# A change to a kernel

A Trainium2 kernel in raw Bass. Each change is traced through the code before it is run; then its result is given, and at the end why.

## The inputs

The reference program's inputs, by name, type and shape:

~~~text
L0_attn_x: float32 [8, 1024, 256]
L0_attn_Wq: float32 [256, 256]
L0_attn_bq: float32 [256]
L0_attn_Wk: float32 [256, 256]
L0_attn_bk: float32 [256]
L0_attn_Wv: float32 [256, 256]
L0_attn_bv: float32 [256]
L0_attn_Wo: float32 [256, 256]
L0_attn_bo: float32 [256]
L0_attn_g1: float32 [256]
L0_attn_b1: float32 [256]
L0_attn_W1: float32 [256, 1024]
L0_attn_c1: float32 [1024]
L0_attn_W2: float32 [1024, 256]
L0_attn_c2: float32 [256]
L0_attn_g2: float32 [256]
L0_attn_b2: float32 [256]
L0_ffn_gate_w: float32 [8, 256]
L0_ffn_expert_w: float32 [8, 256, 256]
~~~

## The kernel

This version passes the check below. Parts that the changes do not touch are left out, as marked.

~~~python
from contextlib import ExitStack
import concourse.bass as bass
from concourse import mybir
from concourse.alu_op_type import AluOpType as ALU
ACT = mybir.ActivationFunctionType
F32 = mybir.dt.float32
F16 = mybir.dt.float16
BF16 = mybir.dt.bfloat16
AX = mybir.AxisListType
P = 128
W = 64
HD = 16
WS = 16.0
KONE = 256.0
NEG = -1.0e30
# ... lines 16 to 21 stand in the diff
        self.sem, self.per, self.credit = sem, per, credit
    def at(self, b, k):
        return b * self.per + (k + self.credit)
def build(nc, x, Wq, bq_c, Wk, bk_c, Wv, bv, Wo, bo, g1_c, b1, W1, c1_c, W2, c2, g2, b2, gateT, expT, b1_c, out):
    NB, S, D = x.shape
    F = W1.shape[1]
    E = gateT.shape[1]
    H = D // HD
    T = S // P
    DC = D // P
    FC = F // P
    HALF = S // 2
    TH = T // 2
    G = H // 4
# ... lines 36 to 47 stand in the diff
            return ctx.enter_context(nc.sbuf_tensor(name, shape, dt))
        def count(name, per, credit=0):
            return Count(ctx.enter_context(nc.semaphore(name)), per, credit)
        ident = sb("ident", [P, P], F32)
        mask = sb("mask", [P, 3, WIN], BF16)
        ones16 = sb("ones16", [P, P], F16)
# ... lines 54 to 58 left out
        ex_h, ex_l = sb("ex_h", [P, DC, E, D], F16), sb("ex_l", [P, DC, E, D], F16)
        dg_h, dg_l = sb("dg_h", [P, DC, P], F16), sb("dg_l", [P, DC, P], F16)
        rowb = sb("rowb", [P, D], F16)
        bqk = sb("bqk", [P, 4], F32)
        cols = sb("cols", [P, 2, DC], F32)
# ... lines 64 to 69 stand in the diff
        xnbo = sb("xnbo", [P, T, D], F32)
        res_r = sb("res_r", [P, T, D], F32)
        tr_h, tr_l = sb("tr_h", [P, DC, S], F16), sb("tr_l", [P, DC, S], F16)
        pool1 = sb("pool1", [P, 2, 4, S], F16)
        pool0 = sb("pool0", [P, 2, 8, HALF], F16)
        pool2 = sb("pool2", [P, 3 * 4 * QW], F32)
        q_s = sb("q_s", [P, H, S + 2 * W], F16)
        k_s = sb("k_s", [P, H // 2, S + 2 * W], F16)
        v_a = sb("v_a", [P, T, H, VW], F32)
        m_sb = sb("m_sb", [P, H, T], F32)
        mT = sb("mT", [4 * T, G, P], F16)
# ... lines 81 to 86 stand in the diff
        mv = sb("mv", [P, 3, T, 2], F32)
# ... lines 88 to 94 stand in the diff
        oT = pool0[:, :, :, :].rearrange("p a c t -> p (a c t)").bitcast(F32).rearrange("p (g t) -> p g t", g=G)
        prob = pool2[:, :].rearrange("p (s h q) -> p s h q", s=3, h=4)
# ... lines 97 to 103 stand in the diff
        SB, TB, OB, MB = bank[0:2], bank[2:4], bank[4:6], bank[6:8]
        QB = TB + MB
        wa_in, wb_in = count("wa_in", 0), count("wb_in", 0)
        prep_hi = count("prep_hi", 0)
        prep = count("prep", 0)
        pprep = count("pprep", 0)
        prep_mm = count("prep_mm", 0)
        x_in = count("x_in", 16)
        bn0, ag0, ve0, rs0, nm0 = (count(n, k) for n, k in (("bn0", T), ("ag0", T), ("ve0", 1), ("rs0", 1), ("nm0", 1)))
        xn_rdy = count("xn_rdy", T)
        xT_ps, xT_h, xT_l = count("xT_ps", 4), count("xT_h", 4), count("xT_l", 4)
# ... lines 115 to 122 stand in the diff
        res_st, res_in, out_st = count("res_st", 16), count("res_in", 16), count("out_st", 16, credit=1)
        S_ps, mx = count("S_ps", 2 * STEPS), count("mx", 2 * STEPS)
        mT_ps, mT_ev, mrow = count("mT_ps", G), count("mT_ev", G), count("mrow", 32 * G)
        mx_st = count("mx_st", 16 * G)
        ST_ps, ex_done, masked, pv = (count(n, k) for n, k in (("ST_ps", 2 * STEPS), ("exp_done", 2 * STEPS), ("masked", 2 * STEPS), ("pv", STEPS)))
# ... lines 128 to 131 left out
        u_ps, gel, g_hi, g_lo = (count(n, 2 * FC) for n in ("u_ps", "gel", "g_hi", "g_lo"))
        f_ps, bn2, ag2, ve2, rs2, f1 = (count(n, T) for n in ("f_ps", "bn2", "ag2", "ve2", "rs2", "f1"))
        f2 = count("f2", T, credit=1)
        passed = ctx.enter_context(nc.semaphore("passed"))
# ... lines 136 to 145 left out
        def _(sp):
# ... lines 147 to 155 left out
            def load_weights_b():
                for dst, src in (
# ... lines 158 to 162 left out
                    (rows[:, 0], c2.partition_broadcast(P)), (rows[:, 1], b1.partition_broadcast(P)),
                ):
                    sp.dma_start(dst, src).then_inc(wb_in.sem, 16)
# ... lines 166 to 171 stand in the diff
                    for half, (src, done) in enumerate(((qk_h, qk_hi), (qk_l, qk_lo))):
                        sp.wait_ge(done.sem, done.at(b, 4 * qk + 4))
                        sp.dma_start(pair_dram[half, 2 * qk:2 * qk + 2].rearrange("o p s -> p o s"),
                                     src[:, 2 * qk:2 * qk + 2, :]).then_inc(pair_st.sem, 16)
                    sp.wait_ge(pair_st.sem, pair_st.at(b, 32 * (qk + 1)))
                    for a in range(2):
                        for slot in range(3):
# ... lines 179 to 182 left out
                            sp.dma_start(dst, src).then_inc(stack.sem, 16)
                for a in range(2):
# ... lines 185 to 192 stand in the diff
                sp.wait_ge(out_st.sem, out_st.at(b, 0))
                sp.dma_start(res_r[:, :, :], res_dram[b]).then_inc(res_in.sem, 16)
            def max_rows(b, g):
                sp.wait_ge(mT_ev.sem, mT_ev.at(b, g + 1))
                sp.dma_start(max_dram[g].rearrange("h (t c) -> (h t) c", t=T), mT[:, g, :]).then_inc(mx_st.sem, 16)
                sp.wait_ge(mx_st.sem, mx_st.at(b, 16 * (g + 1)))
                for a in range(2):
                    r = W * a + 3 * HD
                    sp.dma_start(q_s[r:r + 1, 4 * g + a:4 * g + 4:2, W:W + S],
                                 max_dram[g:g + 1, a::2, :]).then_inc(mrow.sem, 16)
            def store_out(b):
                sp.wait_ge(f2.sem, f2.at(b, T))
                sp.dma_start(out_v[b], res_r[:, :, :]).then_inc(out_st.sem, 16)
            def turn(b, last):
                max_rows(b, 1)
                if not last:
                    load_x(b + 1)
                load_res(b)
# ... lines 211 to 227 stand in the diff
            turn(NB - 1, True)
            sp.wait_ge(out_st.sem, out_st.at(NB - 1, 16))
        @block.gpsimd
        def _(pool):
            done = 0
            def step(ins):
                nonlocal done
                ins.then_inc(pprep.sem, 1)
                done += 1
                pool.wait_ge(pprep.sem, done)
# ... lines 238 to 245 left out
            step(nc.gpsimd.memset(ident[:, :], 0.0))
            step(nc.gpsimd.memset(neghalf[:, :], -0.5))
            step(nc.gpsimd.affine_select(out=ident[:, :], in_=ident[:, :], compare_op=ALU.not_equal, fill=1.0,
                                         base=0, pattern=[[-1, P]], channel_multiplier=1))
            rstd(0, 0, ve0, rs0)
# ... lines 251 to 256 stand in the diff
            step(nc.gpsimd.memset(mask[:, :, :], 0.0))
            step(nc.gpsimd.memset(ones16[:, :], 1.0))
            step(nc.gpsimd.memset(rowb[:, :], 0.0))
            for r in (3 * HD, W + 3 * HD):
                q = r - HD
                step(nc.gpsimd.affine_select(out=k_s[q:q + 32, :, :], in_=k_s[q:q + 32, :, :], compare_op=ALU.not_equal,
                                             fill=KONE, base=-HD, pattern=[[0, H // 2], [0, S + 2 * W]],
                                             channel_multiplier=1))
            for a in range(2):
                part = mask[W * a:W * a + W, :, :]
                step(nc.gpsimd.affine_select(out=part, in_=part, compare_op=ALU.is_ge, fill=NEG, base=0,
# ... lines 268 to 273 stand in the diff
            def band(b, k):
                pool.wait_ge(ex_done.sem, ex_done.at(b, 2 * k + 2))
                pool.sem_inc(passed, 1)
                p = prob[:, k % 3, :, 0:2 * W]
                nc.gpsimd.affine_select(out=p, in_=p, compare_op=ALU.is_ge, fill=0.0, base=0,
                                        pattern=[[0, 4], [1, 2 * W]], channel_multiplier=-1).then_inc(masked.sem, 1)
                p = prob[:, k % 3, :, 2 * W:QW]
                nc.gpsimd.affine_select(out=p, in_=p, compare_op=ALU.is_ge, fill=0.0, base=0,
                                        pattern=[[0, 4], [-1, 2 * W]], channel_multiplier=1).then_inc(masked.sem, 1)
            def residual(b):
                pool.wait_ge(xn_rdy.sem, xn_rdy.at(b, T))
                nc.gpsimd.tensor_tensor(x_sb[:, :, :], x_sb[:, :, :], xn[:, :, :], ALU.add).then_inc(res_p.sem, 1)
                pool.wait_ge(res_p.sem, res_p.at(b, 1))
                nc.gpsimd.tensor_tensor(x_sb[:, :, :], x_sb[:, :, :], bc[:, 3:4, :].broadcast_to([P, T, D]),
                                        ALU.add).then_inc(res_p.sem, 1)
            def residual_attn(b, first=False):
                if not first:
# ... lines 291 to 296 stand in the diff
                    if k == 19 and not last:
                        rstd(b + 1, 0, ve0, rs0)
                if not last:
                    residual(b + 1)
# ... lines 301 to 306 stand in the diff
            residual(0)
# ... lines 308 to 313 stand in the diff
        @block.vector
        def _(dve):
            done = 0
            def step(ins, wait=False):
                nonlocal done
                ins.then_inc(prep.sem, 1)
                done += 1
                if wait:
                    dve.wait_ge(prep.sem, done)
# ... lines 323 to 344 left out
            def weights_c(t):
                low(w2_h[:, t], w2_l[:, t], SW2[:, t], 4 * DC + 1)
                c, w = t // TH, F // TH
                f = slice(t % TH * w, t % TH * w + w)
                low(w1_h[:, c, f], w1_l[:, c, f], SW1[:, c, f], 4 * DC + 2 + c)
            def weights_d():
                dve.wait_ge(pprep.sem, N_PPREP)
                step(nc.vector.tensor_tensor(rows[:, 0], rows[:, 0], rows[:, 1], ALU.add), wait=True)
                step(nc.vector.tensor_scalar(rowb[0:1, :], rows[0:1, 0], WS, None, ALU.mult))
                step(nc.vector.tensor_scalar(rows[32:33, 1], rows[32:33, 0], WS, None, ALU.mult), wait=True)
                step(nc.vector.tensor_copy(rowb[32:33, :], rows[32:33, 1]), wait=True)
                step(nc.vector.tensor_tensor(rowb[32:33, :], rows[32:33, 1], rowb[32:33, :], ALU.subtract))
                for c in range(DC):
                    step(nc.vector.tensor_scalar(ftmp[:, c, 0:P], ident[:, :], cols[:, 0, c:c + 1], None, ALU.mult), wait=True)
# ... lines 359 to 366 stand in the diff
                dve.wait_ge(x_in.sem, x_in.at(b, 16))
                for t in range(T):
                    bn(b, 0, t, x_sb[:, t, :], bn0, t)
                dve.wait_ge(bn0.sem, bn0.at(b, T))
                dve.sem_inc(passed, 1)
# ... lines 372 to 374 left out
                nc.vector.tensor_scalar(ve[:, 0, :], mv[:, 0, :, 1], EPS, None, ALU.add).then_inc(ve0.sem, 1)
# ... lines 376 to 384 left out
            def c2_stage(b, first=False):
# ... lines 386 to 401 left out
                nc.vector.tensor_reduce(mx8[:, 0, :], sc[:, :, :], AX.X, ALU.max).then_inc(onehot.sem, 1)
                dve.wait_ge(onehot.sem, onehot.at(b, 1))
                nc.vector.tensor_tensor(oh[:, :, :], sc[:, :, :], mx8[:, 0, :].unsqueeze(2).broadcast_to([P, T, E]),
                                        ALU.is_ge).then_inc(onehot.sem, 1)
                dve.wait_ge(onehot.sem, onehot.at(b, 2))
                iota_b = iota8[:, :].unsqueeze(1).broadcast_to([P, T, E])
                nc.vector.tensor_tensor(oh2[:, :, :], oh[:, :, :], iota_b, ALU.mult).then_inc(onehot.sem, 1)
                dve.wait_ge(onehot.sem, onehot.at(b, 3))
                nc.vector.tensor_reduce(mx8[:, 1, :], oh2[:, :, :], AX.X, ALU.min).then_inc(onehot.sem, 1)
                dve.wait_ge(onehot.sem, onehot.at(b, 4))
# ... lines 412 to 433 stand in the diff
                for pu in range(2):
                    u = 2 * j + pu
                    dve.wait_ge(S_ps.sem, S_ps.at(b, u + 1))
                    dve.sem_inc(passed, 1)
                    for i in range(2):
                        h = 4 * g + 2 * pu + i
                        ins = nc.vector.tensor_tensor_reduce(
# ... lines 441 to 487 left out
            def f_out(b, t):
# ... lines 489 to 492 left out
                nc.vector.scalar_tensor_tensor(out=res_r[:, t, :], in0=ftmp[:, t % 2, :], scalar=rs[:, 2, t:t + 1],
                                               in1=res_r[:, t, :], op0=ALU.mult, op1=ALU.add).then_inc(f2.sem, 1)
            def gelu_low(b, u):
                hf, c = divmod(u, FC)
                dve.wait_ge(g_hi.sem, g_hi.at(b, u + 1))
                nc.vector.tensor_tensor(gL[hf][:, c, :], g32[:, u % 2, :], gH[hf][:, c, :], ALU.subtract).then_inc(g_lo.sem, 1)
            def d_stage(b, last):
                for u in range(4):
                    hf, c = divmod(u, DC)
# ... lines 502 to 513 stand in the diff
                            max_cols(b + 1, 0)
                        maxima(b + 1, T + t)
                    f_out(b, t)
            def turn(b, last):
# ... lines 518 to 524 left out
                if not last:
                    xn_low(b + 1)
                b_stage(b)
                if last:
# ... lines 529 to 535 stand in the diff
            xn_low(0)
# ... lines 537 to 544 stand in the diff
                maxima(0, j)
            with dve.Fori(0, NB - 1) as b:
# ... lines 547 to 549 left out
        def _(act):
            def high(hi, src):
                nc.scalar.activation(hi, src, ACT.Copy, scale=WS).then_inc(prep_hi.sem, 1)
# ... lines 553 to 559 left out
            def weights_b():
# ... lines 561 to 564 left out
                act.wait_ge(prep.sem, N_PREP_W1)
                for c in range(DC):
                    high(w1_h[:, c], SW1[:, c])
            def norm(b, i, src, dst, rdy, tiles=range(T)):
                for t in tiles:
                    nc.scalar.activation(dst[:, t, :], src[:, t, :], ACT.Identity, bias=nm[:, i, t:t + 1],
                                         scale=rs[:, i, t:t + 1]).then_inc(rdy.sem, 1)
            def xn_tile(b, t, first=False):
                if t == 0:
# ... lines 574 to 580 stand in the diff
                act.wait_ge(xT_ps.sem, xT_ps.at(b, u + 1))
                nc.scalar.activation(tr_h[:, c, hf * HALF:hf * HALF + HALF], MB[u % 2][:, :], ACT.Copy).then_inc(xT_h.sem, 1)
            def c2_stage(b):
                for u in range(8):
                    o, hf = divmod(u, 2)
# ... lines 586 to 592 stand in the diff
                    u = 2 * k + pu
                    act.wait_ge(ST_ps.sem, ST_ps.at(b, u + 1))
                    nc.scalar.activation(prob[:, k % 3, 2 * pu:2 * pu + 2, :], TB[u % 2][:, :].rearrange("p (h q) -> p h q", h=2),
                                         ACT.Exp, scale=EXP_SCALE).then_inc(ex_done.sem, 1)
            def heads_out(b, g, hf):
                act.wait_ge(pv.sem, pv.at(b, T * g + (5 if hf == 0 else T)))
                nc.scalar.activation(oT[:, g, hf * HALF:hf * HALF + HALF], OB[hf][:, :], ACT.Copy).then_inc(oT_ev.sem, 1)
# ... lines 600 to 605 left out
            def turn(b, last):
# ... lines 607 to 629 left out
                for u in range(4):
                    hf, c = divmod(u, DC)
                    act.wait_ge(nT_ps.sem, nT_ps.at(b, u + 1))
                    nc.scalar.activation(tr_h[:, c, hf * HALF:hf * HALF + HALF], MB[u % 2][:, :], ACT.Copy).then_inc(nT_h.sem, 1)
                for u in range(2 * FC):
# ... lines 635 to 637 left out
                    act.wait_ge(u_ps.sem, u_ps.at(b, u + 1))
                    if u >= 2:
                        act.wait_ge(g_lo.sem, g_lo.at(b, u - 1))
# ... lines 641 to 646 stand in the diff
            for u in range(4):
# ... lines 648 to 653 stand in the diff
            turn(NB - 1, True)
        @block.tensor
        def _(pe):
            pe.sem_inc(f2.sem, f2.credit)
            def b1_w1():
                pe.wait_ge(wb_in.sem, 16 * N_WB)
                for f in range(FC):
                    for c in range(DC):
                        mm = nc.tensor.matmul(MB[0][:, f:f + 1], SW1[:, c, f * P:f * P + P], cols[:, 1, c:c + 1],
                                              start=(c == 0), stop=(c == DC - 1))
                mm.then_inc(prep_mm.sem, 1)
            def triple(dst, lh, ll, rh, rl, start, stop):
                n = len(lh)
                for c in range(n):
                    nc.tensor.matmul(dst, lh[c], rh[c], start=start and c == 0, stop=False)
                    nc.tensor.matmul(dst, lh[c], rl[c], start=False, stop=False)
                for c in range(n):
                    mm = nc.tensor.matmul(dst, ll[c], rh[c], start=False, stop=stop and c == n - 1)
                return mm
# ... lines 673 to 684 left out
            def c2_stage(b, first):
                for u in range(8):
# ... lines 687 to 693 left out
                    mm = triple(QB[u % 4][:, :], [wqk_h[:, c, f] for c in range(DC)], [wqk_l[:, c, f] for c in range(DC)],
                                [tr_h[:, c, s] for c in range(DC)], [tr_l[:, c, s] for c in range(DC)], True, True)
                    mm.then_inc(qk_ps.sem, 1)
                for t in range(T):
                    if t >= 2:
                        pe.wait_ge(v_ev.sem, v_ev.at(b, 2 * (t - 1)))
                    elif not first:
                        pe.wait_ge(r1.sem, r1.at(b - 1, T))
                    s = slice(t * P, t * P + P)
# ... lines 703 to 723 stand in the diff
                    if not first or u >= 2:
                        pe.wait_ge(mx.sem, mx.at(b, u - 1))
                    for i in range(2):
                        h = 4 * g + 2 * pu + i
                        for bl in range(2):
                            w0 = (2 * t + bl) * W
                            mm = nc.tensor.matmul(SB[u % 2][W * bl:W * bl + W, i * WIN:i * WIN + WIN],
                                                  q_s[:, h, W + w0:2 * W + w0], k_s[:, h // 2, w0:w0 + WIN],
                                                  start=True, stop=True)
                    mm.then_inc(S_ps.sem, 1)
            def max_cols(b, g):
                pe.wait_ge(mx.sem, mx.at(b, 2 * T * (g + 1)))
                nc.tensor.transpose(MB[g % 2][0:4 * T, 0:P], m_sb[:, 4 * g:4 * g + 4, :].rearrange("p h t -> p (h t)"),
# ... lines 737 to 742 stand in the diff
                if u >= 2:
                    pe.wait_ge(ex_done.sem, ex_done.at(b, u - 1))
                for i in range(2):
                    h = 4 * g + 2 * pu + i
                    mm = nc.tensor.matmul(TB[u % 2][:, i * QW:i * QW + QW], k_s[:, h // 2, W + t * P:W + t * P + P],
                                          q_s[:, h, t * P:t * P + QW], start=True, stop=True)
                mm.then_inc(ST_ps.sem, 1)
# ... lines 750 to 772 left out
            def b_stage(b, last):
                for s in range(T + 4):
# ... lines 775 to 787 left out
                    if 2 <= s < T + 2:
# ... lines 789 to 792 left out
                        for c in range(DC):
                            mm = nc.tensor.transpose(TB[t % 2][:, c * P:c * P + P], attn[:, t % 2, c * P:c * P + P], ident[:, :])
                        mm.then_inc(t2_ps.sem, 1)
                    if s >= 4:
# ... lines 797 to 800 left out
                        for c in range(DC):
                            mm = nc.tensor.matmul(OB[t % 2][:, 0:D], aT[:, t % 2, c, :], wo[:, c, :], start=(c == 0), stop=(c == DC - 1))
                        mm.then_inc(wo_ps.sem, 1)
            def w1_unit(b, u, last):
                hf, f = divmod(u, FC)
                pe.wait_ge(nT_l.sem, nT_l.at(b, DC * hf + DC))
# ... lines 807 to 813 stand in the diff
                            [tr_h[:, c, s] for c in range(DC)], [tr_l[:, c, s] for c in range(DC)], True, True)
                mm.then_inc(u_ps.sem, 1)
            def w2_tile(b, t, last):
                hf = t // TH
                pe.wait_ge(g_lo.sem, g_lo.at(b, FC * (hf + 1)))
# ... lines 819 to 828 left out
                mm = triple(dst, [gH[hf][:, f, s] for f in range(FC)], [gL[hf][:, f, s] for f in range(FC)],
                            [w2_h[:, f] for f in range(FC)], [w2_l[:, f] for f in range(FC)], False, True)
                mm.then_inc(f_ps.sem, 1)
            def d_stage(b, last):
                for u in range(4):
                    pe.wait_ge(n1_rdy.sem, n1_rdy.at(b, TH * (u // DC) + TH))
# ... lines 835 to 848 stand in the diff
                        scores(b + 1, T + t)
            def turn(b, last):
# ... lines 851 to 861 left out
                    if k >= LAG:
                        values(b, k - LAG)
# ... lines 864 to 870 stand in the diff
                xn_transposes(0, u, first=True)
            pe.wait_ge(prep.sem, N_PREP_A)
            c2_stage(0, True)
# ... lines 874 to 880 stand in the diff
                    max_cols(0, 0)
                scores(0, j, first=True)
            with pe.Fori(0, NB - 1) as b:
# ... lines 884 to 891 stand in the diff
def kernel(**inputs):
    import numpy as _np
# ... lines 894 to 898 left out
    def add(name, a):
# ... lines 900 to 917 left out
~~~

## The check

Each version is built for the chip and then run in the instruction-level simulator with its race detector on. The run must end, and the outputs must be finite and agree with the reference within bounds. A version can fail by a data race, a semaphore race, a deadlock, NaN or inf, wrong values, a read of memory that it has not written, or a refusal by the build. The simulator fills memory that was never written with NaN and refuses most reads of bytes that still belong to an earlier tile.

## Change 1, to the kernel above

~~~diff
--- before.py
+++ after.py
@@ -16,6 +16,7 @@
 EPS = 1e-5
 LEAD = 16
 MAX_AT = 1
+ROUTE_POS = 9
 LAG = 2
 class Count:
     def __init__(self, sem, per, credit=0):
@@ -36,12 +37,16 @@
     STEPS = G * T
     WIN = 3 * W
     QW = 4 * W
+    NT = T + E - 1
+    RUN = 3
     EXP_SCALE = HD ** -0.5 / (WS * WS)
     VW = 32
     x_v = x.rearrange("b (t p) d -> b p t d", p=P)
     out_v = out.rearrange("b (t p) d -> b p t d", p=P)
     res_dram = nc.dram_tensor("res_dram", (NB, P, T, D), F32, kind="Internal").ap()
     pair_dram = nc.dram_tensor("pair_dram", (2, 4, P, S), F16, kind="Internal").ap()
+    xs_dram = nc.dram_tensor("xs_dram", (NT * P, D), F32, kind="Internal").ap()
+    ys_dram = nc.dram_tensor("ys_dram", (NT * P, D), F32, kind="Internal").ap()
     max_dram = nc.dram_tensor("max_dram", (G, 4, S), F16, kind="Internal").ap()
     with ExitStack() as ctx:
         def sb(name, shape, dt):
@@ -64,6 +69,10 @@
         c1c = sb("c1c", [P, FC], F32)
         bc = sb("bc", [P, 4, D], F32)
         iota8 = sb("iota8", [P, E], F32)
+        before = sb("before", [P, P], F16)
+        upto = sb("upto", [P, E, E], F32)
+        full = sb("full", [P, E], F32)
+        tile_no = sb("tile_no", [P, NT], F32)
         neghalf = sb("neghalf", [P, T], F32)
         x_sb = sb("x_sb", [P, T, D], F32)
         xn = sb("xn", [P, T, D], F32)
@@ -81,6 +90,12 @@
         sc = sb("sc", [P, T, E], F32)
         oh = sb("oh", [P, T, E], F32)
         oh2 = sb("oh2", [P, T, E], F32)
+        oh16 = sb("oh16", [P, T + 1, E], F16)
+        cnt = sb("cnt", [P, E, E], F32)
+        tiles = sb("tiles", [P, 3, E], F32)
+        own = sb("own", [P, NT, E - 1], F32)
+        posf, pos = sb("posf", [P, T], F32), sb("pos", [P, T], mybir.dt.uint32)
+        tef, te = sb("tef", [P, NT], F32), sb("te", [P, NT], mybir.dt.uint32)
         mx8 = sb("mx8", [P, 2, T], F32)
         rec = sb("rec", [P, T, H], F32)
         st = sb("st", [P, 3, T, 6], F32)
@@ -88,7 +103,6 @@
         ve = sb("ve", [P, 3, T], F32)
         rs = sb("rs", [P, 3, T], F32)
         nm = sb("nm", [P, 2, T], F32)
-        ftmp = sb("ftmp", [P, 2, D], F32)
         qk_h, qk_l = pool1[:, 0], pool1[:, 1]
         gH = [pool0[:, 0], pool1[:, 0].rearrange("p a (c t) -> p (a c) t", c=2)]
         gL = [pool0[:, 1], pool1[:, 1].rearrange("p a (c t) -> p (a c) t", c=2)]
@@ -97,7 +111,11 @@
         n1 = pool2[:, 0:T * D].rearrange("p (t d) -> p t d", t=T)
         g32 = pool2[:, T * D:T * D + 2 * HALF].rearrange("p (s t) -> p s t", s=2)
         stage = pool2[:, :]
-        rows = stage[:, 1560:1560 + 2 * D].rearrange("p (a d) -> p a d", a=2)
+        ftmp = pool2[:, T * D:T * D + 2 * D].rearrange("p (a d) -> p a d", a=2)
+        rows = pool2[:, (T + 2) * D:(T + 4) * D].rearrange("p (a d) -> p a d", a=2)
+        xs_h, xs_l = (pool2[:, (T + 2 + i) * D:(T + 3 + i) * D].bitcast(F16).rearrange("p (s c q) -> p s c q", s=2, c=DC) for i in range(2))
+        xs = xn[:, 0:2 * RUN, :]
+        ys = xn[:, 2 * RUN:T, :]
         attn = g32[:, 0, :].rearrange("p (s d) -> p s d", s=2)
         aT = g32[:, 1, :].rearrange("p (s c q) -> p s c q", s=2, c=DC)
         bank = [ctx.enter_context(nc.psum_tensor(f"bank{i}", [P, 512], F32)) for i in range(8)]
@@ -115,8 +133,15 @@
         qk_ps, qk_hi, qk_lo = count("qk_ps", 8), count("qk_hi", 8), count("qk_lo", 8)
         v_ps, v_ev = count("v_ps", T), count("v_ev", 2 * T)
         onehot = count("onehot", 6)
+        rank_ps, route = count("rank_ps", 1), count("route", 12)
+        scat = count("scat", 16 * T)
+        xs_in = [count(f"xs_in{i}", 16 * ((NT // RUN + 1 - i) // 2)) for i in range(2)]
+        y_st = [count(f"y_st{i}", 16 * ((NT + 1 - i) // 2)) for i in range(2)]
+        xs_ps, xs_hi, xs_lo = count("xs_ps", NT), count("xs_hi", NT), count("xs_lo", NT)
+        y_ps, y_ev = count("y_ps", NT), count("y_ev", NT)
+        y_in, res_y = count("y_in", 16 * T), count("res_y", 1, credit=1)
         res_p = count("res_p", 3)
-        ex_ps, ex_ev = count("ex_ps", T * E // 2), count("ex_ev", T * E)
+        xs_fill = count("xs_fill", 0)
         NSTACK = 2 * 2 * 3 + 2
         stack = count("stack", 16 * NSTACK)
         pair_st = count("pair_st", 16 * 4)
@@ -166,6 +191,8 @@
             def load_x(b, first=False):
                 if not first:
                     sp.wait_ge(res_st.sem, res_st.at(b, 0))
+                    sp.sem_inc(passed, 1)
+                    sp.wait_ge(res_y.sem, res_y.at(b - 1, 0))
                 sp.dma_start(x_sb[:, :, :], x_v[b]).then_inc(x_in.sem, 16)
             def stacks(b):
                 for qk in range(2):
@@ -185,8 +212,27 @@
                     r = W * a + 3 * HD
                     sp.dma_start(q_s[r:r + 1, a:H:2, W:W + S], q_s[r:r + 1, 1 - a:H:2, W:W + S]).then_inc(stack.sem, 16)
             def store_res(b):
-                sp.wait_ge(ex_ev.sem, ex_ev.at(b, T * E))
+                sp.wait_ge(res_p.sem, res_p.at(b, 2))
                 sp.dma_start(res_dram[b], x_sb[:, :, :]).then_inc(res_st.sem, 16)
+            def load_sorted(b, g):
+                if g == 0:
+                    sp.wait_ge(scat.sem, scat.at(b, 16 * T))
+                    sp.sem_inc(passed, 1)
+                    sp.wait_ge(res_p.sem, res_p.at(b, 3))
+                if g >= 2:
+                    sp.wait_ge(xs_ps.sem, xs_ps.at(b, RUN * (g - 1)))
+                sp.dma_start(xs[:, g % 2 * RUN:g % 2 * RUN + RUN, :],
+                             xs_dram[g * RUN * P:(g + 1) * RUN * P, :].rearrange("(t p) d -> p t d", p=P)).then_inc(xs_in[g % 2].sem, 16)
+            def sorted_tiles(b, rows_too):
+                load_sorted(b, 0)
+                load_sorted(b, 1)
+                for i in range(NT):
+                    sp.wait_ge(y_ev.sem, y_ev.at(b, i + 1))
+                    sp.dma_start(ys_dram[i * P:i * P + P, :], ys[:, i % 2, :]).then_inc(y_st[i % 2].sem, 16)
+                    if i % RUN == RUN - 1 and i // RUN + 2 < NT // RUN:
+                        load_sorted(b, i // RUN + 2)
+                    if i == 5 and rows_too:
+                        max_rows(b, 0)
             def load_res(b):
                 sp.wait_ge(res_st.sem, res_st.at(b, 16))
                 sp.sem_inc(passed, 1)
@@ -211,17 +257,20 @@
                 for g in range(2, G):
                     max_rows(b, g)
                 if not last:
+                    store_res(b + 1)
                     stacks(b + 1)
-                    store_res(b + 1)
-                    max_rows(b + 1, 0)
+                    sorted_tiles(b + 1, True)
                 store_out(b)
             sp.sem_inc(out_st.sem, out_st.credit)
+            sp.sem_inc(res_y.sem, res_y.credit)
             load_x(0, first=True)
             load_weights_a()
             load_weights_b()
+            sp.dma_start(xs_dram, x.rearrange("b s d -> (b s) d")[0:NT * P, :]).then_inc(xs_fill.sem, 16)
             sp.wait_ge(pprep.sem, N_PPREP)
+            store_res(0)
             stacks(0)
-            store_res(0)
+            sorted_tiles(0, False)
             max_rows(0, 0)
             with sp.Fori(0, NB - 1) as b:
                 turn(b, False)
@@ -251,6 +300,7 @@
             step(nc.gpsimd.iota(iota8[:, :], pattern=[[1, E]], base=-E, channel_multiplier=0, allow_small_or_imprecise_dtypes=True))
             step(nc.gpsimd.memset(v_a[:, :, :, :], 0.0))
             step(nc.gpsimd.memset(v_a[:, :, :, HD:HD + 1], 1.0))
+            step(nc.gpsimd.memset(oh16[:, :, :], 0.0))
             assert done == N_PPREP_V
             step(nc.gpsimd.memset(q_s[:, :, :].rearrange("p h s -> p (h s)").bitcast(F32), 0.0))
             step(nc.gpsimd.memset(k_s[:, :, :].rearrange("p h s -> p (h s)").bitcast(F32), 0.0))
@@ -268,6 +318,14 @@
                                              pattern=[[0, 3], [1, WIN]], channel_multiplier=-1))
                 step(nc.gpsimd.affine_select(out=part, in_=part, compare_op=ALU.is_ge, fill=NEG, base=2 * W,
                                              pattern=[[0, 3], [-1, WIN]], channel_multiplier=1))
+            step(nc.gpsimd.memset(before[:, :], 1.0))
+            step(nc.gpsimd.affine_select(out=before[:, :], in_=before[:, :], compare_op=ALU.is_gt, fill=0.0,
+                                         base=0, pattern=[[1, P]], channel_multiplier=-1))
+            step(nc.gpsimd.memset(upto[:, :, :], 1.0))
+            step(nc.gpsimd.affine_select(out=upto[:, :, :], in_=upto[:, :, :], compare_op=ALU.is_ge, fill=0.0,
+                                         base=0, pattern=[[1, E], [-1, E]], channel_multiplier=0))
+            step(nc.gpsimd.iota(full[:, :], pattern=[[P, E]], base=0, channel_multiplier=0, allow_small_or_imprecise_dtypes=True))
+            step(nc.gpsimd.iota(tile_no[:, :], pattern=[[1, NT]], base=0, channel_multiplier=0, allow_small_or_imprecise_dtypes=True))
             step(nc.gpsimd.memset(mask[0:W, 0, 0:W], NEG))
             step(nc.gpsimd.memset(mask[W:P, 2, 2 * W:WIN], NEG))
             assert done == N_PPREP
@@ -291,6 +349,27 @@
                     pool.wait_ge(r1.sem, r1.at(b, 0))
                 nc.gpsimd.tensor_tensor(xnbo[:, :, :], xn[:, :, :], bc[:, 0:1, :].broadcast_to([P, T, D]),
                                         ALU.add).then_inc(res_p.sem, 1)
+            def send(b):
+                for t in range(T):
+                    if t == 0:
+                        pool.wait_ge(route.sem, route.at(b, ROUTE_POS))
+                        pool.sem_inc(passed, 1)
+                    nc.gpsimd.indirect_dma_start(out=xs_dram[:, :], out_offset=bass.IndirectOffsetOnAxis(ap=pos[:, t:t + 1], axis=0),
+                                                 in_=xn[:, t, :], in_offset=None).then_inc(scat.sem, 16)
+            def fetch(b, last):
+                for sent in y_st:
+                    pool.wait_ge(sent.sem, sent.at(b + 1, 0))
+                    pool.sem_inc(passed, 1)
+                if not last:
+                    pool.wait_ge(res_st.sem, res_st.at(b + 1, 16))
+                    pool.sem_inc(passed, 1)
+                for t in range(T):
+                    nc.gpsimd.indirect_dma_start(out=x_sb[:, t, :], out_offset=None, in_=ys_dram[:, :],
+                                                 in_offset=bass.IndirectOffsetOnAxis(ap=pos[:, t:t + 1], axis=0)).then_inc(y_in.sem, 16)
+                pool.wait_ge(res_in.sem, res_in.at(b, 16))
+                pool.sem_inc(passed, 1)
+                pool.wait_ge(y_in.sem, y_in.at(b, 16 * T))
+                nc.gpsimd.tensor_tensor(res_r[:, :, :], res_r[:, :, :], x_sb[:, :, :], ALU.add).then_inc(res_y.sem, 1)
             def turn(b, last):
                 for k in range(STEPS):
                     band(b, k)
@@ -301,6 +380,9 @@
                 rstd(b, 1, ve1, rs1)
                 if not last:
                     residual_attn(b + 1)
+                fetch(b, last)
+                if not last:
+                    send(b + 1)
                 for t in range(T):
                     rstd(b, 2, ve2, rs2, t)
             pool.wait_ge(wa_in.sem, 16 * N_WA)
@@ -308,6 +390,8 @@
             pool.wait_ge(wb_in.sem, 16 * N_WB)
             pool.wait_ge(prep.sem, N_PREP_EX)
             residual_attn(0, first=True)
+            pool.wait_ge(xs_fill.sem, 16)
+            send(0)
             with pool.Fori(0, NB - 1) as b:
                 turn(b, False)
             turn(NB - 1, True)
@@ -359,8 +443,7 @@
                     step(nc.vector.tensor_scalar(dg_h[:, c], ftmp[:, c, 0:P], WS, None, ALU.mult), wait=True)
                     step(nc.vector.scalar_tensor_tensor(out=dg_l[:, c], in0=ftmp[:, c, 0:P], scalar=WS, in1=dg_h[:, c],
                                                         op0=ALU.mult, op1=ALU.subtract))
-                assert done == N_PREP, done
-                dve.wait_ge(prep.sem, done)
+                assert done == N_PREP_D, done
             def bn(b, i, t, src, bnc, k):
                 nc.vector.bn_stats(st[:, i, t, :], src).then_inc(bnc.sem, 1)
             def c1_stage(b):
@@ -412,22 +495,48 @@
                 nc.vector.tensor_tensor(oh[:, :, :], iota_b, mx8[:, 1, :].unsqueeze(2).broadcast_to([P, T, E]),
                                         ALU.is_equal).then_inc(onehot.sem, 1)
                 dve.wait_ge(onehot.sem, onehot.at(b, 5))
-                nc.vector.tensor_scalar(oh[:, :, :], oh[:, :, :], 1.0 / WS, None, ALU.mult).then_inc(onehot.sem, 1)
-                dve.wait_ge(onehot.sem, onehot.at(b, 6))
-            def experts(b, first=False):
-                dve.wait_ge(res_p.sem, res_p.at(b, 2))
-                for u in range(T * E // 2):
-                    t, pr = divmod(u, E // 2)
-                    dve.wait_ge(ex_ps.sem, ex_ps.at(b, u + 1))
-                    for j in range(2):
-                        e = 2 * pr + j
-                        if e:
-                            dve.wait_ge(ex_ev.sem, ex_ev.at(b, 2 * u + j))
-                        nc.vector.scalar_tensor_tensor(
-                            out=x_sb[:, t, :], in0=TB[u % 2][:, j * D:j * D + D], scalar=oh[:, t, e:e + 1],
-                            in1=x_sb[:, t, :], op0=ALU.mult, op1=ALU.add).then_inc(ex_ev.sem, 1)
-                    if first and pr == E // 2 - 1:
-                        weights_c(t)
+                nc.vector.tensor_copy(oh16[:, 0:T, :], oh[:, :, :]).then_inc(onehot.sem, 1)
+            def routing(b, first=False):
+                ps = SB[0][:, 0:(T + 1) * E].rearrange("p (t e) -> p t e", e=E)
+                n = 0
+                def then(ins):
+                    nonlocal n
+                    ins.then_inc(route.sem, 1)
+                    n += 1
+                dve.wait_ge(rank_ps.sem, rank_ps.at(b, 1))
+                then(nc.vector.tensor_tensor(cnt[:, :, :], ps[:, T, :].unsqueeze(2).broadcast_to([P, E, E]),
+                                             full[:, :].unsqueeze(1).broadcast_to([P, E, E]), ALU.is_gt))
+                dve.wait_ge(route.sem, route.at(b, n))
+                then(nc.vector.tensor_reduce(tiles[:, 0, :], cnt[:, :, :], AX.X, ALU.add))
+                dve.wait_ge(route.sem, route.at(b, n))
+                then(nc.vector.tensor_tensor(cnt[:, :, :], tiles[:, 0:1, :].broadcast_to([P, E, E]), upto[:, :, :], ALU.mult))
+                dve.wait_ge(route.sem, route.at(b, n))
+                then(nc.vector.tensor_reduce(tiles[:, 1, :], cnt[:, :, :], AX.X, ALU.add))
+                dve.wait_ge(route.sem, route.at(b, n))
+                then(nc.vector.tensor_tensor(tiles[:, 2, :], tiles[:, 1, :], tiles[:, 0, :], ALU.subtract))
+                dve.wait_ge(route.sem, route.at(b, n))
+                then(nc.vector.scalar_tensor_tensor(out=oh2[:, :, :], in0=tiles[:, 2:3, :].broadcast_to([P, T, E]), scalar=float(P),
+                                                    in1=ps[:, 0:T, :], op0=ALU.mult, op1=ALU.add))
+                dve.wait_ge(route.sem, route.at(b, n))
+                then(nc.vector.tensor_tensor(oh2[:, :, :], oh2[:, :, :], oh[:, :, :], ALU.mult))
+                dve.wait_ge(route.sem, route.at(b, n))
+                then(nc.vector.tensor_reduce(posf[:, :], oh2[:, :, :], AX.X, ALU.add))
+                dve.wait_ge(route.sem, route.at(b, n))
+                if not first:
+                    dve.sem_inc(passed, 1)
+                    dve.wait_ge(y_in.sem, y_in.at(b - 1, 16 * T))
+                then(nc.vector.tensor_copy(pos[:, :], posf[:, :]))
+                assert n == ROUTE_POS
+                then(nc.vector.tensor_tensor(own[:, :, :], tiles[:, 1:2, 0:E - 1].broadcast_to([P, NT, E - 1]),
+                                             tile_no[:, :].unsqueeze(2).broadcast_to([P, NT, E - 1]), ALU.is_le))
+                dve.wait_ge(route.sem, route.at(b, n))
+                then(nc.vector.tensor_reduce(tef[:, :], own[:, :, :], AX.X, ALU.add))
+                dve.wait_ge(route.sem, route.at(b, n))
+                then(nc.vector.tensor_copy(te[:, :], tef[:, :]))
+            def xs_low(b, i):
+                dve.wait_ge(xs_hi.sem, xs_hi.at(b, i + 1))
+                nc.vector.tensor_tensor(xs_l[:, i % 2, :, :], TB[i % 2][:, 0:D].rearrange("p (c q) -> p c q", c=DC),
+                                        xs_h[:, i % 2, :, :], ALU.subtract).then_inc(xs_lo.sem, 1)
             def maxima(b, j):
                 g, t = divmod(j, T)
                 v = 0 if t == 0 else 2 if t == T - 1 else 1
@@ -502,12 +611,18 @@
                     dve.wait_ge(nT_h.sem, nT_h.at(b, u + 1))
                     s = slice(hf * HALF, hf * HALF + HALF)
                     nc.vector.tensor_tensor(tr_l[:, c, s], MB[u % 2][:, :], tr_h[:, c, s], ALU.subtract).then_inc(nT_l.sem, 1)
+                if not last:
+                    routing(b + 1)
                 for u in range(2 * FC):
                     gelu_low(b, u)
                     if u % 2 and not last:
                         maxima(b + 1, u // 2)
-                dve.wait_ge(res_in.sem, res_in.at(b, 16))
+                dve.wait_ge(res_y.sem, res_y.at(b, 1))
+                dve.sem_inc(passed, 1)
                 for t in range(T):
+                    for i in range(2 * t, min(2 * t + 2, NT)):
+                        if not last:
+                            xs_low(b + 1, i)
                     f_stats(b, t)
                     if not last:
                         if t == 1:
@@ -529,7 +644,6 @@
                     nm1_stage(b)
                 else:
                     c2_stage(b + 1)
-                    experts(b + 1)
                 d_stage(b, last)
             c1_stage(0)
             weights_a()
@@ -537,8 +651,15 @@
             dve.wait_ge(pprep.sem, N_PPREP_V)
             c2_stage(0, first=True)
             weights_b()
-            experts(0, first=True)
+            dve.wait_ge(pprep.sem, N_PPREP)
+            routing(0, first=True)
             weights_d()
+            for i in range(NT):
+                xs_low(0, i)
+                if i < T:
+                    weights_c(i)
+            assert done == N_PREP, done
+            dve.wait_ge(prep.sem, done)
             for j in range(LEAD):
                 if j == 10:
                     max_cols(0, 0)
@@ -574,7 +695,9 @@
                     act.wait_ge(nm0.sem, nm0.at(b, 1))
                     act.sem_inc(passed, 1)
                     if not first:
-                        act.wait_ge(res_p.sem, res_p.at(b, 0))
+                        for sent in y_st:
+                            act.wait_ge(sent.sem, sent.at(b, 0))
+                            act.sem_inc(passed, 1)
                 norm(b, 0, x_sb, xn, xn_rdy, (t,))
             def xn_high(b, u):
                 hf, c = divmod(u, DC)
@@ -586,7 +709,20 @@
                     act.wait_ge(qk_ps.sem, qk_ps.at(b, u + 1))
                     nc.scalar.activation(qk_h[:, o, hf * HALF:hf * HALF + HALF], QB[u % 4][:, :], ACT.Identity,
                                          bias=bqk[:, o:o + 1]).then_inc(qk_hi.sem, 1)
+            def xs_high(b, i):
+                act.wait_ge(xs_ps.sem, xs_ps.at(b, i + 1))
+                nc.scalar.activation(xs_h[:, i % 2, :, :], TB[i % 2][:, 0:D].rearrange("p (c q) -> p c q", c=DC),
+                                     ACT.Copy).then_inc(xs_hi.sem, 1)
+            def y_out(b, i):
+                act.wait_ge(y_ps.sem, y_ps.at(b, i + 1))
+                act.sem_inc(passed, 1)
+                if i >= 2:
+                    act.wait_ge(y_st[i % 2].sem, y_st[i % 2].at(b, 16 * (i // 2)))
+                nc.scalar.activation(ys[:, i % 2, :], TB[i % 2][:, 0:D], ACT.Copy, scale=1.0 / WS).then_inc(y_ev.sem, 1)
             def exps(b, k):
+                if k == 2:
+                    act.wait_ge(f2.sem, f2.at(b, 0))
+                    act.sem_inc(passed, 1)
                 if k >= 3:
                     act.wait_ge(pv.sem, pv.at(b, k - 2))
                 for pu in range(2):
@@ -641,6 +777,14 @@
                     nc.scalar.activation(g32[:, u % 2, :], TB[u % 2][:, :], ACT.Gelu_apprx_tanh, bias=c1c[:, c:c + 1],
                                          scale=1.0 / WS).then_inc(gel.sem, 1)
                 gelu_high(b, 2 * FC - 1)
+                if not last:
+                    act.wait_ge(g_lo.sem, g_lo.at(b, 2 * FC))
+                    act.sem_inc(passed, 1)
+                    for t in range(T):
+                        for i in range(2 * t, min(2 * t + 2, NT)):
+                            xs_high(b + 1, i)
+                        for i in range(2 * t, min(2 * t + 2, NT)):
+                            y_out(b + 1, i)
             weights_a()
             for t in range(T):
                 xn_tile(0, t, first=True)
@@ -648,6 +792,12 @@
                 xn_high(0, u)
             c2_stage(0)
             weights_b()
+            act.wait_ge(prep.sem, N_PREP_D)
+            for t in range(T):
+                for i in range(2 * t, min(2 * t + 2, NT)):
+                    xs_high(0, i)
+                for i in range(2 * t, min(2 * t + 2, NT)):
+                    y_out(0, i)
             act.wait_ge(prep.sem, N_PREP)
             with act.Fori(0, NB - 1) as b:
                 turn(b, False)
@@ -703,21 +853,41 @@
                     mm = triple(OB[t % 2][:, 0:D + E], [tr_h[:, c, s] for c in range(DC)], [tr_l[:, c, s] for c in range(DC)],
                                 [wvg_h[:, c] for c in range(DC)], [wvg_l[:, c] for c in range(DC)], True, True)
                     mm.then_inc(v_ps.sem, 1)
-            def experts(b, first=False):
-                for u in range(T * E // 2):
-                    t, pr = divmod(u, E // 2)
-                    if u < 2:
-                        pe.wait_ge(qk_lo.sem, qk_lo.at(b, 8))
-                    else:
-                        pe.wait_ge(ex_ev.sem, ex_ev.at(b, 2 * (u - 1)))
-                    s = slice(t * P, t * P + P)
-                    e = slice(2 * pr, 2 * pr + 2)
-                    mm = triple(TB[u % 2][:, :], [tr_h[:, c, s] for c in range(DC)], [tr_l[:, c, s] for c in range(DC)],
-                                [ex_h[:, c, e] for c in range(DC)], [ex_l[:, c, e] for c in range(DC)], True, True)
-                    mm.then_inc(ex_ps.sem, 1)
+            def ranks(b, first=False):
+                pe.wait_ge(onehot.sem, onehot.at(b, 6))
+                if not first:
+                    pe.wait_ge(mx.sem, mx.at(b, 0))
+                nc.tensor.matmul(SB[0][:, 0:(T + 1) * E], before[:, :], oh16[:, :, :].rearrange("p t e -> p (t e)"),
+                                 start=True, stop=True)
+                for t in range(T):
+                    mm = nc.tensor.matmul(SB[0][:, (t + 1) * E:(T + 1) * E], ones16[:, :],
+                                          oh16[:, t:t + 1, :].broadcast_to([P, T - t, E]), start=False, stop=True,
+                                          skip_group_check=True)
+                mm.then_inc(rank_ps.sem, 1)
+            def sorted_transposes(b, i):
+                if i % RUN == 0:
+                    g = i // RUN
+                    pe.wait_ge(xs_in[g % 2].sem, xs_in[g % 2].at(b, 16 * (g // 2 + 1)))
+                if i >= 2:
+                    pe.wait_ge(y_ev.sem, y_ev.at(b, i - 1))
+                for c in range(DC):
+                    mm = nc.tensor.transpose(TB[i % 2][:, c * P:c * P + P], xs[:, i % (2 * RUN), c * P:c * P + P], ident[:, :])
+                mm.then_inc(xs_ps.sem, 1)
+            def sorted_expert(b, i):
+                if i == 0:
+                    pe.wait_ge(route.sem, route.at(b, 12))
+                    pe.sem_inc(passed, 1)
+                e = nc.values_load(te[0:1, i:i + 1], engines=[mybir.EngineType.PE], min_val=0, max_val=E - 1,
+                                   skip_runtime_bounds_check_because="it counts how many of E - 1 experts end before the tile")
+                pe.wait_ge(xs_lo.sem, xs_lo.at(b, i + 1))
+                we = [[w[:, c, bass.ds(e, 1), :] for c in range(DC)] for w in (ex_h, ex_l)]
+                mm = triple(TB[i % 2][:, 0:D], [xs_h[:, i % 2, c, :] for c in range(DC)], [xs_l[:, i % 2, c, :] for c in range(DC)],
+                            we[0], we[1], True, True)
+                mm.then_inc(y_ps.sem, 1)
             def scores(b, j, first=False, half=None):
                 g, t = divmod(j, T)
                 if j == 0 and not half:
+                    pe.wait_ge(route.sem, route.at(b, 6))
                     pe.wait_ge(stack.sem, stack.at(b, 16 * NSTACK))
                 for pu in range(2) if half is None else (half,):
                     u = 2 * j + pu
@@ -737,6 +907,8 @@
                                     ident[:, :]).then_inc(mT_ps.sem, 1)
             def scores_t(b, k, pu):
                 g, t = divmod(k, T)
+                if k == 0 and pu == 0:
+                    pe.wait_ge(y_ev.sem, y_ev.at(b, NT))
                 if t == 0 and pu == 0:
                     pe.wait_ge(mrow.sem, mrow.at(b, 32 * (g + 1)))
                 u = 2 * k + pu
@@ -807,7 +979,7 @@
                 if u >= 2:
                     pe.wait_ge(gel.sem, gel.at(b, u - 1))
                 elif not last:
-                    pe.wait_ge(ex_ev.sem, ex_ev.at(b + 1, T * E))
+                    pe.wait_ge(qk_lo.sem, qk_lo.at(b + 1, 8))
                 s = slice(hf * HALF, hf * HALF + HALF)
                 fs = slice(f * P, f * P + P)
                 mm = triple(TB[u % 2][:, :], [w1_h[:, c, fs] for c in range(DC)], [w1_l[:, c, fs] for c in range(DC)],
@@ -835,14 +1007,24 @@
                     if u >= 2:
                         pe.wait_ge(nT_l.sem, nT_l.at(b, u - 1))
                     elif not last:
-                        pe.wait_ge(xT_l.sem, xT_l.at(b + 1, 4))
+                        pe.wait_ge(qk_lo.sem, qk_lo.at(b + 1, 8))
                     transposes(n1, u, nT_ps)
+                    if u == 1 and not last:
+                        ranks(b + 1)
                 for u in range(2 * FC):
                     w1_unit(b, u, last)
                     if u % 2 and not last:
                         scores(b + 1, u // 2)
                 for t in range(T):
+                    for i in range(2 * t, min(2 * t + 2, NT)):
+                        if not last:
+                            if i == 0:
+                                pe.wait_ge(gel.sem, gel.at(b, 2 * FC))
+                            sorted_transposes(b + 1, i)
                     w2_tile(b, t, last)
+                    for i in range(2 * t, min(2 * t + 2, NT)):
+                        if not last:
+                            sorted_expert(b + 1, i)
                     if not last:
                         if t == 1:
                             max_cols(b + 1, 0)
@@ -864,7 +1046,6 @@
                 b_stage(b, last)
                 if not last:
                     c2_stage(b + 1, False)
-                    experts(b + 1)
                 d_stage(b, last)
             pe.wait_ge(pprep.sem, 3)
             for u in range(4):
@@ -874,7 +1055,13 @@
             pe.wait_ge(qk_lo.sem, qk_lo.at(0, 8))
             b1_w1()
             pe.wait_ge(prep.sem, N_PREP_EX)
-            experts(0)
+            pe.wait_ge(pprep.sem, N_PPREP)
+            ranks(0, first=True)
+            for t in range(T):
+                for i in range(2 * t, min(2 * t + 2, NT)):
+                    sorted_transposes(0, i)
+                for i in range(2 * t, min(2 * t + 2, NT)):
+                    sorted_expert(0, i)
             pe.wait_ge(prep.sem, N_PREP)
             for j in range(LEAD):
                 if j == 10:
@@ -884,8 +1071,8 @@
                 turn(b, False)
             turn(NB - 1, True)
 N_WA, N_WB = 8, 12
-N_PPREP_V, N_PPREP = 6, 19
-N_PREP_A, N_PREP_W1, N_PREP_EX, N_PREP = 7, 10, 12, 39
+N_PPREP_V, N_PPREP = 7, 26
+N_PREP_A, N_PREP_W1, N_PREP_EX, N_PREP_D, N_PREP = 7, 10, 12, 23, 39
 _INS = ["L0_attn_x", "L0_attn_Wq", "L0_attn_bq", "L0_attn_Wk", "L0_attn_bk", "L0_attn_Wv", "L0_attn_bv", "L0_attn_Wo",
         "L0_attn_bo", "L0_attn_g1", "L0_attn_b1", "L0_attn_W1", "L0_attn_c1", "L0_attn_W2", "L0_attn_c2",
         "L0_attn_g2", "L0_attn_b2", "L0_ffn_gate_w", "L0_ffn_expert_w"]
~~~

### Trace

1. Inventory, in diff order.
 - Constants ROUTE_POS=9, NT, RUN=3; DRAM xs_dram, ys_dram.
 - SBUF before, upto, full, tile_no, oh16, cnt, tiles, own, posf/pos, tef/te. ftmp and rows move into pool2; xs_h/xs_l also lie there; xs/ys lie in xn.
 - Semaphores rank_ps, route(12), scat, xs_in[2], y_st[2], xs_*, y_*, y_in, res_y(credit 1), xs_fill; ex_ps/ex_ev go.
 - SP: load_x gains a res_y wait; store_res waits on res_p; load_sorted, sorted_tiles, the fill.
 - Pool: seven set-up steps, send, fetch.
 - DVE: oh16 copy, routing, xs_low; experts go; weights_c follows weights_d.
 - ACT: xs_high, y_out, an f2 wait at k==2, xn_tile waits on y_st.
 - PE: ranks, sorted_transposes, sorted_expert; new waits in scores, scores_t, w1_unit, transposes.
 - Counts 7, 26, 23.

2. Shapes. The aliases fit D=256, S=1024, T=8, E=8, FC=8, so NT=15 in five runs. xs_in per-batch counts are 48 and 32 (3 and 2 loads); y_st 128 and 112 (8 and 7 stores). These match the loops. The fill reads 1920 rows of x, which needs NB of at least 2.

3. Constants. Pool adds oh16 (1), before (2), upto (2), full and tile_no (2): 19+7=26, and oh16 precedes the N_PPREP_V assert: 7. weights_d makes 5+2*3=11 steps: 12+11=23. weights_c makes two per t: 23+16=39. Routing increments twelve times, with `pos` as the ninth. All agree.

4. Algorithm. `before` keeps q-p>0, so as lhsT it counts earlier partitions. Each ones16 matmul adds tile t's totals to columns of later tiles and column T; oh16[:,T] is zero. Only the first has start=True, so all 72 columns have their bits set and the later eight add. cnt>128j summed gives ceil(cnt/128). upto keeps i>=j, so tiles[1] is the inclusive end and tiles[2] the start. Position is start*128+rank, masked by oh, which is one-hot through min and is_equal. te counts ends <= tile number, at most 7. At most 15 tiles are used. The factor 1/WS moves from oh into y_out. Values agree with the old sum.

5. Does moving ftmp and rows destroy anything? Floats 2048..2560 of pool2 are ftmp and g32 slot 0; 2560..3072 are rows, xs_h, xs_l and g32 slot 1. In set-up, ACT writes xs_h only after `act.wait_ge(prep.sem, N_PREP_D)`, and DVE's wait=True steps finish the rows reads. In d_stage, all gelu_low steps precede f_stats on DVE, and ACT waits `g_lo.at(b, 2 * FC)`. The next writer is prob slot 2, floats 2048..3072, at k==2; `act.wait_ge(f2.sem, f2.at(b, 0))` means 8b+1, thus all f_out of b-1. xs readers ended at the y_ps that ACT itself waited for. The staging of SW1 and SW2 is left out; 2048-float weights cannot fit beyond the old rows end at 2072.

6. xn as xs and ys. load_sorted g=0 waits scat at 128 per batch, the full sum of eight scatters, and `res_p.at(b, 3)`, so the scatters and residual_attn have read xn. Slots: g=2 overwrites 0..2 after xs_ps 3; g=3 after 6; g=4 after 9. Transposes 6 and 12 wait xs_in[0] at 32 and 48, transpose 9 waits xs_in[1] at 32. ys slot i%2 waits the store of i-2; i=14 needs 112 on y_st[0], seven stores. xn_tile(b) waits both y_st for the previous batch. This closes in both directions.

7. PSUM TB. Trip t=0: transposes 0 and 1 wait gel 16, so the gelu reads of TB ended. xs_high reads, then xs_low after xs_hi, then the expert overwrites after xs_lo. Trip t=3: transpose 6 waits y_ev 5, tile 4's copy. Last: t=7 handles tile 14 alone. scores_t(0) waits y_ev 15. xs_h slot reuse at i follows y_ps(i-2), which ACT waited for in y_out. Removing ex_ev from w1_unit leaves QB's readers, closed by `qk_lo.at(b + 1, 8)`. The bank of w2_tile is left out.

8. SB[0] in ranks. It waits `mx.at(b, 0)`, all earlier maxima. routing reads it in operations 1 and 6, and `pe.wait_ge(route.sem, route.at(b, 6))` precedes scores j=0. No bank conflict appears.

9. Could pos or x_sb be overwritten early? pos(b+1) waits `y_in.at(b - 1, 16 * T)` for its own b, so fetch(b) has used it. fetch(b) writes x_sb after `res_st.at(b + 1, 16)`; load_x(b+1) waits res_y >= b+1, which is credit plus fetch(b-1). The last fetch has no res_st wait, but the preceding fetch waited for that same store. ys_dram is rewritten only after scat, whose issuer had waited y_in. xs_dram is rewritten only after route(b+1), long after its last load.

10. Deadlock. Pool fetch(b) needs SP's store_res(b+1), which now precedes stacks and sorted_tiles, and needs residual(b+1) earlier on Pool. DVE routing(b+1) waits fetch(b); fetch needs only r1, ve1 and stores already past. send(b+1) then frees SP. SP at i==5 waits mT_ev: tiles 4 and 5 belong to t=2, and PE's max_cols is at t==1, after maxima 0..7. DVE f_out(0) needs rstd, which follows send on Pool; send needs only route 9. ACT's y_out(2t) needs the expert of the same t, which needs xs_lo issued before f_stats. No cycle.

11. Operands. DVE takes one PSUM input per instruction (cnt, oh2, xs_low). The Trainium skill forbids GpSimd touching PSUM; send and fetch touch SBUF and DRAM alone. It also asks for unique indices within one scatter DMA; positions are unique. A [P,1,D] moving operand with a flat destination has the form of the old two-expert slice. Fifteen values_load per body use PE registers; a limit is not shown. SBUF shrinks: ftmp frees 2048 bytes, the new tensors take under 1900.

12. One remaining question: eight scatters are in flight with `out=xs_dram[:, :]`. Their actual rows are disjoint, so no two touch one byte; a detector that counted the whole pattern would object, and nothing printed says it does.

13. Forecast. No fault was found. The riskiest accesses are the xs loads over xn, closed by the scat and res_p waits, and the overlapping scatter patterns, closed by disjoint positions. A pass is the likelier result, with residual risk from scatter accounting and left-out lines.

Verdict before the run: it passes the check (chance of passing: 69 in 100).

### Result

The version passed the check.

## Why change 1 passed

A near version failed with a data race:

~~~text
RaceCondition: Single-core race (core 0)
WRITE(oh16) without proper synchronization with prior op WRITE(oh16) which is DVE instruction #59, but this WRITE is only synchronized with DVE instructions through #17.
Prior Instruction I-1088 : DVE TensorCopy wait:S[onehot]>=5 out=[dt.float16@oh16_set:[[72, 128], [1, 64]]] in=[dt.float32@oh_set:[[64, 128], [1, 64]]]  update:S[onehot]++1
Current Instruction I-437 :  PL Memset wait:S[pprep]>=23 out=[dt.float16@oh16_set:[[72, 128], [1, 72]]] mode=Const constant=0  update:S[pprep]++1
~~~

From that version to this one (the hunks that bear on the fault; 10 others are left out):

~~~diff
--- before.py
+++ after.py
@@ -901,4 +908,6 @@
             def scores_t(b, k, pu):
                 g, t = divmod(k, T)
+                if k == 0 and pu == 0:
+                    pe.wait_ge(y_ev.sem, y_ev.at(b, NT))
                 if t == 0 and pu == 0:
                     pe.wait_ge(mrow.sem, mrow.at(b, 32 * (g + 1)))
@@ -1063,5 +1072,5 @@
             turn(NB - 1, True)
 N_WA, N_WB = 8, 12
-N_PPREP_V, N_PPREP = 6, 26
+N_PPREP_V, N_PPREP = 7, 26
 N_PREP_A, N_PREP_W1, N_PREP_EX, N_PREP_D, N_PREP = 7, 10, 12, 23, 39
 _INS = ["L0_attn_x", "L0_attn_Wq", "L0_attn_bq", "L0_attn_Wk", "L0_attn_bk", "L0_attn_Wv", "L0_attn_bv", "L0_attn_Wo",
~~~

The place where the near version broke is `oh16` in the first batch. It has two writers: Pool's set-up memset of all 72 columns, and DVE's `nc.vector.tensor_copy(oh16[:, 0:T, :], oh[:, :, :])`, which writes the first 64.

Here the memset is Pool's seventh step, ahead of `assert done == N_PPREP_V`, and N_PPREP_V is 7. DVE runs `dve.wait_ge(pprep.sem, N_PPREP_V)` before `c2_stage(0, first=True)`. Each Pool `step` increments on completion, so 7 means the memset has finished before the copy is issued. PE reads after `onehot.at(b, 6)` and, in the first batch, after `pprep` reaches N_PPREP.

The near version had N_PPREP_V at 6. Its memset line is not printed, but the message and the total of 26 place it late, after the iota of `tile_no`: the Pool Memset waits `S[pprep]>=23`, so it is step 24, and the TensorCopy waiting `S[onehot]>=5` is unordered with it. DVE had waited for 6 only. A memset landing last would zero the one-hot rows and so the ranks.

The deciding rule, that a write must be ordered with an earlier write of the same bytes by another engine, comes from the message; the Trainium skill's overview likewise calls unsynchronised access to one memory a real hazard. A chip run of either version: not run.

The trace in hindsight. The forecast was right, but no step named the wait that orders the two writers of `oh16`. Step 3 came nearest: it counted the memset before the assert, giving 7, without following that number to DVE's wait.

Step 10 is false in "fetch needs only r1, ve1 and stores already past": `fetch` also waits `res_in.at(b, 16)`. That load is issued by `load_res(b)` in SP's `turn(b)`, ahead of `store_res(b + 1)`, so no cycle follows.

Step 1 is wrong that `rows` moves into pool2: it already lay there, as a slice of `stage`, and only its offset changes.

The counts hold on recounting, among them 26, 23, 39, 48 and 32, 128 and 112. Step 5 rests partly on staging lines that are left out, and step 7 leaves the bank of `w2_tile` open. The pass settles, for the build and the simulator only, step 12's overlapping scatter patterns and step 11's register doubt.

To carry over. When a change adds a buffer that one engine clears at set-up and another later fills, find the filler's first write and check that the semaphore count it waited for includes the clear, not merely that the readers' count does.
